# A change to a kernel

A Trainium2 kernel in raw Bass. Each change is traced through the code before it is run; then its result is given, and at the end why.

## The reference

~~~python
import numpy as np
import jax
import jax.numpy as jnp
def _softmax(x, axis=-1):
    return jax.nn.softmax(x, axis=axis)
def _gelu(x):
    return jax.nn.gelu(x, approximate=True)
def _silu(x):
    return jax.nn.silu(x)
def _sigmoid(x):
    return jax.nn.sigmoid(x)
def _layernorm(x, axis=-1, eps=1e-05):
    m = jnp.mean(x, axis=axis, keepdims=True)
    v = jnp.var(x, axis=axis, keepdims=True)
    return (x - m) / jnp.sqrt(v + eps)
def _scatter_add(tgt, idx, src, axis=0):
    return tgt.at[idx].add(src)
def _segment_sum(src, seg, n):
    return jax.ops.segment_sum(src, seg, n)
kernel_name = 'mk_gnn_resnorm_d2_gnn_r8_18dec5'
def setup_inputs(seed: int=0):
    np.random.seed(seed)
    _w = jnp.asarray
    def _rec_inputs():
        import jax
        import jax.numpy as jnp
        _gk = jax.random.key(seed)
        x = 0.0001712 + 1 * jax.random.normal(jax.random.fold_in(_gk, 1), (12500, 16), jnp.float32)
        src = jax.random.randint(jax.random.fold_in(_gk, 2), (400000,), 0, 12500, jnp.int32)
        dst = jax.random.randint(jax.random.fold_in(_gk, 3), (400000,), 0, 12500, jnp.int32)
        _o = jnp.argsort(dst, stable=True)
        src = src[_o]
        dst = dst[_o]
        edge_attr_16 = 2.32446e-05 + 1 * jax.random.normal(jax.random.fold_in(_gk, 12), (400000, 16), jnp.float32)
        edge_type_8 = jax.random.randint(jax.random.fold_in(_gk, 13), (400000,), 0, 8, jnp.int32)
        return (x, src, dst, edge_attr_16, edge_type_8)
    x, src, dst, edge_attr_16, edge_type_8 = _rec_inputs()
    def _L0_gnn_setup():
        import jax, jax.numpy as jnp
        import numpy as np
        N_NODES = 6250
        N_EDGES = 62500
        IN_F = 16
        OUT_F = 16
        E_DIM = 16
        key = jax.random.key(seed)
        k1, k2, k3, k4, k5 = jax.random.split(key, 5)
        feat = jax.random.normal(k1, (N_NODES, IN_F), dtype=jnp.float32)
        efeat = jax.random.normal(k2, (N_EDGES, E_DIM), dtype=jnp.float32)
        W_e = jax.random.normal(k3, (E_DIM, IN_F * OUT_F), dtype=jnp.float32) * (1.0 / np.sqrt(E_DIM))
        b_e = jnp.zeros((IN_F * OUT_F,), dtype=jnp.float32)
        bias = jnp.zeros((OUT_F,), dtype=jnp.float32)
        src = jax.random.randint(k4, (N_EDGES,), 0, N_NODES, dtype=jnp.int32)
        dst = jax.random.randint(k5, (N_EDGES,), 0, N_NODES, dtype=jnp.int32)
        return {'feat': feat, 'efeat': efeat, 'W_e': W_e, 'b_e': b_e, 'bias': bias, 'src': src, 'dst': dst}
    _L0_gnn_all = _L0_gnn_setup()
    _L0_gnn_in = {k: v for k, v in _L0_gnn_all.items() if k in ('W_e', 'b_e', 'bias')}
    del _L0_gnn_all
    def _L1_gnn_setup():
        import jax, jax.numpy as jnp
        import numpy as np
        N_NODES = 12500
        N_EDGES = 125000
        MSG_DIM = 16
        HID_DIM = 16
        N_EDGE_TYPE = 8
        key = jax.random.key(seed)
        ks = jax.random.split(key, 9)
        features = jax.random.normal(ks[0], (N_NODES, HID_DIM), dtype=jnp.float32)
        edge_src = jax.random.randint(ks[1], (N_EDGES,), 0, N_NODES, dtype=jnp.int32)
        edge_dst = jax.random.randint(ks[2], (N_EDGES,), 0, N_NODES, dtype=jnp.int32)
        edge_type = jax.random.randint(ks[3], (N_EDGES,), 0, N_EDGE_TYPE, dtype=jnp.int32)
        edge_emb = jax.random.normal(ks[4], (N_EDGE_TYPE, MSG_DIM * HID_DIM), dtype=jnp.float32) * 0.1
        s = 1.0 / np.sqrt(HID_DIM)
        w_ih = jax.random.uniform(ks[5], (3 * HID_DIM, MSG_DIM), minval=-s, maxval=s, dtype=jnp.float32)
        w_hh = jax.random.uniform(ks[6], (3 * HID_DIM, HID_DIM), minval=-s, maxval=s, dtype=jnp.float32)
        b_ih = jax.random.uniform(ks[7], (3 * HID_DIM,), minval=-s, maxval=s, dtype=jnp.float32)
        b_hh = jax.random.uniform(ks[8], (3 * HID_DIM,), minval=-s, maxval=s, dtype=jnp.float32)
        return {'features': features, 'edge_src': edge_src, 'edge_dst': edge_dst, 'edge_type': edge_type, 'edge_emb': edge_emb, 'w_ih': w_ih, 'w_hh': w_hh, 'b_ih': b_ih, 'b_hh': b_hh}
    _L1_gnn_all = _L1_gnn_setup()
    _L1_gnn_in = {k: v for k, v in _L1_gnn_all.items() if k in ('edge_emb', 'w_ih', 'w_hh', 'b_ih', 'b_hh')}
    del _L1_gnn_all
    return {'x': x, 'src': src, 'dst': dst, 'edge_attr_16': edge_attr_16, 'edge_type_8': edge_type_8, 'L0_gnn_W_e': _L0_gnn_in['W_e'], 'L0_gnn_b_e': _L0_gnn_in['b_e'], 'L0_gnn_bias': _L0_gnn_in['bias'], 'L1_gnn_edge_emb': _L1_gnn_in['edge_emb'], 'L1_gnn_w_ih': _L1_gnn_in['w_ih'], 'L1_gnn_w_hh': _L1_gnn_in['w_hh'], 'L1_gnn_b_ih': _L1_gnn_in['b_ih'], 'L1_gnn_b_hh': _L1_gnn_in['b_hh']}
def reference(x, src, dst, edge_attr_16, edge_type_8, L0_gnn_W_e, L0_gnn_b_e, L0_gnn_bias, L1_gnn_edge_emb, L1_gnn_w_ih, L1_gnn_w_hh, L1_gnn_b_ih, L1_gnn_b_hh):
    import jax
    import jax.numpy as jnp
    def _L0_gnn_ref(feat, efeat, W_e, b_e, bias, src, dst):
        import jax, jax.numpy as jnp
        import numpy as np
        N_NODES = 6250
        N_EDGES = 62500
        IN_F = 16
        OUT_F = 16
        E_DIM = 16
        E = efeat.shape[0]
        N, in_f = feat.shape
        out_f = bias.shape[0]
        ew = (efeat @ W_e + b_e).reshape(E, in_f, out_f)
        msg = jnp.einsum('ei,eio->eo', feat[src], ew)
        summed = jax.ops.segment_sum(msg, dst, num_segments=N)
        cnt = jax.ops.segment_sum(jnp.ones((E,), feat.dtype), dst, num_segments=N)
        neigh = summed / jnp.maximum(cnt, 1.0)[:, None]
        return neigh + bias
    def _L1_gnn_ref(features, edge_src, edge_dst, edge_type, edge_emb, w_ih, w_hh, b_ih, b_hh):
        import jax, jax.numpy as jnp
        import numpy as np
        N_NODES = 12500
        N_EDGES = 125000
        MSG_DIM = 16
        HID_DIM = 16
        N_EDGE_TYPE = 8
        n_nodes = features.shape[0]
        A = edge_emb[edge_type].reshape(-1, MSG_DIM, HID_DIM)
        h_src = features[edge_src]
        msg = jnp.einsum('emh,eh->em', A, h_src)
        m = jax.ops.segment_sum(msg, edge_dst, num_segments=n_nodes)
        gi = m @ w_ih.T + b_ih
        gh = features @ w_hh.T + b_hh
        i_r, i_z, i_n = jnp.split(gi, 3, axis=-1)
        h_r, h_z, h_n = jnp.split(gh, 3, axis=-1)
        r = jax.nn.sigmoid(i_r + h_r)
        z = jax.nn.sigmoid(i_z + h_z)
        n = jnp.tanh(i_n + r * h_n)
        h_new = (1.0 - z) * n + z * features
        return h_new
    x = _layernorm(x + _L0_gnn_ref(x, edge_attr_16, L0_gnn_W_e, L0_gnn_b_e, L0_gnn_bias, src, dst), axis=-1)
    x = _layernorm(x + _L1_gnn_ref(x, src, dst, edge_type_8, L1_gnn_edge_emb, L1_gnn_w_ih, L1_gnn_w_hh, L1_gnn_b_ih, L1_gnn_b_hh), axis=-1)
    return x
_drawn_inputs = setup_inputs
def setup_inputs(seed=0):
    import zlib
    import numpy as np
    out = dict(_drawn_inputs(seed))
    spreads = {'L0_gnn_b_e': (0.0, 0.1), 'L0_gnn_bias': (0.0, 0.1)}
    factors = {}
    for name, (base, spread) in spreads.items():
        noise = np.random.default_rng([zlib.crc32(name.encode()), seed]).standard_normal(out[name].shape)
        drawn = base * np.exp(spread * noise) if base else spread * noise
        out[name] = jnp.asarray(drawn.astype(out[name].dtype))
    for name, factor in factors.items():
        out[name] = (out[name] * factor).astype(out[name].dtype)
    return out
~~~

## The kernel

This version passes the check below. Lines that stand in the diff are not repeated here, as marked.

~~~python
import concourse.bass as bass
from concourse import mybir
P = 128
F = 16
K2 = F * F
ALU = mybir.AluOpType
# ... lines 7 to 18 stand in the diff
    NB = E // BLK
    assert NB * BLK == E and NB % 2 == 1 and NB <= P and T * F == P
    R = 125
    C = N // R
    assert R * C == N
    ZW = K2 + 1 + F
# ... lines 25 to 30 stand in the diff
    h_dram = nc.dram_tensor("h_rows", [N, F], F32, kind="Internal").ap()
    span_dram = nc.dram_tensor("block_span", [NB, 2], I32, kind="Internal").ap()
    from contextlib import ExitStack
    with ExitStack() as ctx:
        def sb(name, shape, dt=F32):
            return ctx.enter_context(nc.sbuf_tensor(name, shape, dt))[tuple(slice(None) for _ in shape)]
        def ps(name, shape):
            return ctx.enter_context(nc.psum_tensor(name, shape, F32))[tuple(slice(None) for _ in shape)]
# ... lines 39 to 46 stand in the diff
        eab = [sb(f"eab{b}", [P, G, F]) for b in range(2)]
# ... lines 48 to 54 stand in the diff
        ones_row = sb("ones_row", [1, NB])
        win_f = sb("win_f", [1, NB])
        win_sum = sb("win_sum", [1, NB + 1])
        win_first = sb("win_first", [1, NB + 1], I32)
        lo_i = sb("lo_i", [P, NB, 2], I32)
        lo_f = sb("lo_f", [P, NB])
        col_i = sb("col_i", [P, P], I32)
        col_f = sb("col_f", [P, P])
        ident = sb("ident", [P, P])
        sumS = sb("sumS", [P, ZW])
        sumT = sb("sumT", [P, 3, P])
        W0 = sb("W0", [P, 3, F + 1])
        A1 = sb("A1", [P, ROWS1])
        gate_w = sb("gate_w", [ROWS1, GC])
# ... lines 69 to 77 stand in the diff
        psT = ps("psT", [P, PB])
        psR = ps("psR", [P, PB])
        psN = ps("psN", [P, 5, PB])
        s_w = sem("s_w")
        s_w0z = sem("s_w0z")
        s_const = sem("s_const")
        s_colf = sem("s_colf")
        s_dr = sem("s_dr")
        s_v = sem("s_v")
        s_span = sem("s_span")
        s_var = sem("s_var")
        s_spd = sem("s_spd")
        s_spr = sem("s_spr")
        s_meta = sem("s_meta")
        s_init = sem("s_init")
        s_agg = [sem(f"s_agg{k}") for k in range(2)]
        s_nt = sem("s_nt")
        s_nv = sem("s_nv")
        s_a = sem("s_a")
        s_h = sem("s_h")
        s_hd = sem("s_hd")
        s_ht = sem("s_ht")
        s_hc = sem("s_hc")
        s_g = sem("s_g")
# ... lines 102 to 162 stand in the diff
            sp.dma_start(A1[:, AGG1:ROWS1], A_t).then_inc(s_w, 16)
            sp.dma_start(gate_w[0:F, 0:2 * F], w_hhT[:, 0:2 * F]).then_inc(s_w, 16)
            sp.dma_start(gate_w[0:F, 3 * F:GC], w_hhT[:, 2 * F:3 * F]).then_inc(s_w, 16)
            sp.dma_start(gate_w[F:F + 1, 0:3 * F], b_ih).then_inc(s_w, 16)
            sp.dma_start(gate_w[F + 1:F + 2, 0:2 * F], b_hh[:, 0:2 * F]).then_inc(s_w, 16)
            sp.dma_start(gate_w[F + 1:F + 2, 3 * F:GC], b_hh[:, 2 * F:3 * F]).then_inc(s_w, 16)
            sp.dma_start(gate_w[AGG1:ROWS1, 0:3 * F], w_ihT).then_inc(s_w, 16)
            sp.dma_start(bias_b[:], bias[0, :].partition_broadcast(R)).then_inc(s_w, 16)
            sp.dma_start(xn[:], x.rearrange("(r c) f -> r c f", c=C)).then_inc(s_w, 16)
# ... lines 172 to 196 stand in the diff
                            ).then_inc(l["got"][buf][j], 16)
                for_each_block(pool, body)
            pool.iota(col_i[:], [[1, P]], base=0, channel_multiplier=0).then_inc(s_const, 1)
            pool.memset(ident[:], 0.0).then_inc(s_const, 1)
# ... lines 201 to 206 stand in the diff
        @block.scalar
# ... lines 208 to 232 stand in the diff
            act.activation(st[2][:], st[1][:], ACT.Sqrt, bias=eps[:, 0:1], scale=1.0 / F).then_inc(s_a, 1)
            for g in range(C // 4):
                act.wait_ge(s_ht, g + 1)
                v = nodeT[0:2 * F, 0:N].rearrange("f (r c) -> f c r", c=C)[:, 4 * g:4 * g + 4, :]
                act.copy(v, psN[0:2 * F, g % 5, 0:4 * R].rearrange("f (c r) -> f c r", r=R)).then_inc(s_hc, 1)
            evacuate(1)
            for g in range(n_gate):
                c0, c1 = 8 * g, min(8 * g + 8, C)
                act.wait_ge(s_g, g + 1)
                act.activation(rz[:, c0:c1, :],
                               psN[0:R, g % 5, 0:GC * (c1 - c0)].rearrange("r (c k) -> r c k", k=GC)[:, :, 0:2 * F],
                               ACT.Sigmoid).then_inc(s_sig, 1)
                act.wait_ge(s_gn, 2 * g + 2)
                act.activation(ya[:, c0:c1, :], ya[:, c0:c1, :], ACT.Tanh).then_inc(s_a, 1)
            act.wait_ge(s_var, 2)
            act.activation(st[2][:], st[1][:], ACT.Sqrt, bias=eps[:, 0:1], scale=1.0 / F).then_inc(s_a, 1)
        @block.tensor
        def _(pe):
# ... lines 251 to 281 stand in the diff
            sums(0)
            pe.wait_ge(s_agg[0], 1)
            for g in range(5):
                for c in range(20 * g, 20 * g + 20):
                    t = pe.transpose(psN[0:R, g, (c - 20 * g) * (F + 1):(c - 20 * g + 1) * (F + 1)],
                                     cols(nodeT[0:F + 1, :], c), ident[0:F + 1, 0:F + 1])
                t.then_inc(s_nt, 1)
            pe.wait_ge(s_h, 1)
            for g in range(C // 4):
                if g >= 5:
                    pe.wait_ge(s_hc, g - 4)
                for c in range(4 * g, 4 * g + 4):
# ... lines 294 to 302 stand in the diff
                    pe.wait_ge(s_gn, 2 * (g - 4))
                for c in range(8 * g, min(8 * g + 8, C)):
                    t = pe.matmul(psN[0:R, g % 5, (c - 8 * g) * GC:(c - 8 * g + 1) * GC],
                                  cols(nodeT, c), gate_w[:], start=True, stop=True)
                t.then_inc(s_g, 1)
        @block.vector
        def _(dve):
            steps = [0]
            def step(ins):
                steps[0] += 1
                ins.then_inc(s_v, 1)
                dve.wait_ge(s_v, steps[0])
            def bc(t, n):
                return t.unsqueeze(2).to_broadcast([t.shape[0], t.shape[1], n])
# ... lines 317 to 332 stand in the diff
                        dve.tensor_tensor(typ_hot[:], col_f[:, 0:T].unsqueeze(1).to_broadcast([P, G, T]),
                                          bc(typ[buf], T), ALU.is_equal).then_inc(l["hot"], 1)
# ... lines 335 to 363 stand in the diff
                step(dve.tensor_tensor(yb[:], ya[:], bc(st[0], F), ALU.subtract))
# ... lines 365 to 406 stand in the diff
            for g in range(5):
                dve.wait_ge(s_nt, g + 1)
                v = psN[0:R, g, 0:20 * (F + 1)].rearrange("r (c f) -> r c f", f=F + 1)
                cs = slice(20 * g, 20 * g + 20)
                step(dve.tensor_scalar(st[0][:, cs], v[:, :, F], 1.0, None, ALU.max))
                step(dve.reciprocal(st[0][:, cs], st[0][:, cs]))
                step(dve.tensor_tensor(ya[:, cs, :], v[:, :, 0:F], bc(st[0][:, cs], F), ALU.mult))
            step(dve.tensor_tensor(ya[:], ya[:], xn[:], ALU.add))
            centre_and_square()
# ... lines 416 to 422 stand in the diff
                v = psN[0:R, g % 5, 0:GC * (c1 - c0)].rearrange("r (c k) -> r c k", k=GC)
                dve.wait_ge(s_sig, g + 1)
                dve.tensor_tensor(ya[:, c0:c1, :], rz[:, c0:c1, 0:F], v[:, :, 3 * F:GC], ALU.mult).then_inc(s_gn, 1)
                dve.wait_ge(s_gn, 2 * g + 1)
                dve.tensor_tensor(ya[:, c0:c1, :], ya[:, c0:c1, :], v[:, :, 2 * F:3 * F], ALU.add).then_inc(s_gn, 1)
            dve.wait_ge(s_a, 1 + n_gate)
            hv = h[:, :, 0:F]
            step(dve.tensor_tensor(yb[:], hv, ya[:], ALU.subtract))
            step(dve.tensor_tensor(yb[:], yb[:], rz[:, :, F:2 * F], ALU.mult))
            step(dve.tensor_tensor(ya[:], ya[:], hv, ALU.add))
            step(dve.tensor_tensor(ya[:], ya[:], yb[:], ALU.add))
            centre_and_square()
            dve.wait_ge(s_a, 2 + n_gate)
            step(dve.reciprocal(st[3][:], st[2][:]))
            dve.tensor_tensor(yb[:], yb[:], bc(st[3], F), ALU.mult).then_inc(s_out, 1)
_INS = ["x", "src", "dst", "edge_attr_16", "edge_type_8", "W_e", "b_e", "bias", "A_t", "w_ihT", "w_hhT", "b_ih", "b_hh"]
def kernel(x, src, dst, edge_attr_16, edge_type_8, L0_gnn_W_e, L0_gnn_b_e, L0_gnn_bias, L1_gnn_edge_emb,
           L1_gnn_w_ih, L1_gnn_w_hh, L1_gnn_b_ih, L1_gnn_b_hh):
    import numpy as np
    import concourse.bacc as bacc
    from concourse.bass_utils import run_bass_kernel_spmd
    n_types = L1_gnn_edge_emb.shape[0]
    given = dict(
        x=x, src=src, dst=dst, edge_attr_16=edge_attr_16, edge_type_8=edge_type_8,
        W_e=np.asarray(L0_gnn_W_e).reshape(K2, F), b_e=np.asarray(L0_gnn_b_e).reshape(F, F),
        bias=np.asarray(L0_gnn_bias).reshape(1, F),
        A_t=np.asarray(L1_gnn_edge_emb).reshape(n_types, F, F).transpose(0, 2, 1).reshape(n_types * F, F),
        w_ihT=np.asarray(L1_gnn_w_ih).T, w_hhT=np.asarray(L1_gnn_w_hh).T,
        b_ih=np.asarray(L1_gnn_b_ih).reshape(1, 3 * F), b_hh=np.asarray(L1_gnn_b_hh).reshape(1, 3 * F))
    nc = bacc.Bacc("TRN2", target_bir_lowering=False, num_devices=1)
    arrays, args = {}, []
    for name in _INS:
        a = np.ascontiguousarray(given[name])
        arrays[f"in_{name}"] = a
        args.append(nc.dram_tensor(f"in_{name}", a.shape, mybir.dt.from_np(a.dtype), kind="ExternalInput").ap())
    args.append(nc.dram_tensor("out_0", x.shape, F32, kind="ExternalOutput").ap())
    build(nc, *args)
    r = run_bass_kernel_spmd(nc, [arrays], core_ids=[0])
    return r.results[0]["out_0"]
~~~

## The check

Each version is built for the chip and then run in the instruction-level simulator with its race detector on. The run must end, and the outputs must be finite and agree with the reference within bounds. A version can fail by a data race, a semaphore race, a deadlock, NaN or inf, wrong values, a read of memory that it has not written, or a refusal by the build. The simulator fills memory that was never written with NaN and refuses most reads of bytes that still belong to an earlier tile.

## Change 1, to the kernel above

~~~diff
--- before.py
+++ after.py
@@ -7,12 +7,18 @@
 ACT = mybir.ActivationFunctionType
 AX = mybir.AxisListType
 F32 = mybir.dt.float32
+F32R = mybir.dt.float32r
 I32 = mybir.dt.int32
 G = 25
-CH = 5
-NCH = G // CH
+H_PE = (5, 7)
+NCH = 5
+TC = 8
+HALF = TC // 2
 BLK = P * G
 LOG_P = 7
+def chunk_cols(k):
+    gp = G - H_PE[k]
+    return [gp * j // (NCH - 1) for j in range(NCH)] + [G]
 def build(nc, x, src, dst, ea, etype, W_e, b_e, bias, A_t, w_ihT, w_hhT, b_ih, b_hh, out):
     N, E = x.shape[0], src.shape[0]
     T = A_t.shape[0] // F
@@ -25,6 +31,8 @@
     NPAD = N + P
     AGG1 = 32
     ROWS1 = AGG1 + F
+    NG = -(-N // (TC * P))
+    HM = max(H_PE)
     n_gate = -(-C // 8)
     GC = 4 * F
     PB = 512
@@ -39,8 +47,19 @@
         def sem(name):
             return ctx.enter_context(nc.semaphore(name))
         nodeT = sb("nodeT", [ROWS1, NPAD])
-        z = [sb(f"z{b}", [P, G, ZW]) for b in range(2)]
+        z_mem = [sb(f"z{b}", [P, G * ZW]) for b in range(2)]
+        z = [m.rearrange("p (g c) -> p g c", c=ZW) for m in z_mem]
         onehot = sb("onehot", [P, G, P])
+        srcb = [sb(f"srcb{b}", [P, HM * P], I32) for b in range(2)]
+        src_mod = sb("src_mod", [P, HM * P], I32)
+        pick = sb("pick", [P, HALF, HM * P], F32R)
+        chunk_node_i = sb("chunk_node_i", [P, TC], I32)
+        chunk_node = sb("chunk_node", [P, TC])
+        table = sb("table", [P, TC, NG, F])
+        table_p = [sb(f"table_{n}", [P, TC * NG * F], F32R) for n in ("hi", "lo")]
+        grp = sb("grp", [P, HM], I32)
+        grp_hot = sb("grp_hot", [P, HM, NG])
+        cand = sb("cand", [P, HM, NG, F])
         xs = [sb(f"xs{b}", [P, G, F]) for b in range(2)]
         idx = [sb(f"idx{b}", [P, G], I32) for b in range(2)]
         dstb = [sb(f"dstb{b}", [P, G], I32) for b in range(2)]
@@ -48,7 +67,7 @@
         typ = [sb(f"typ{b}", [P, G], I32) for b in range(2)]
         typ_hot = sb("typ_hot", [P, G, T])
         rel = sb("rel", [P, G])
-        dst_rows = sb("dst_rows", [NB, BLK], I32)
+        dst_rows = z_mem[0][0:NB, 0:BLK].bitcast(I32)
         span = sb("span", [NB, 2], I32)
         span_hi = sb("span_hi", [NB, 1], I32)
         span_row = sb("span_row", [1, NB, 2], I32)
@@ -69,9 +88,8 @@
         bias_b = sb("bias_b", [R, F])
         xn = sb("xn", [R, C, F])
         h = sb("h", [R, C, 2 * F])
-        ya = sb("ya", [R, C, F])
-        yb = sb("yb", [R, C, F])
-        rz = sb("rz", [R, C, 2 * F])
+        ya, yb = (z_mem[1][0:R, k * C * F:(k + 1) * C * F].rearrange("r (c f) -> r c f", f=F) for k in range(2))
+        rz = z_mem[1][0:R, 2 * C * F:4 * C * F].rearrange("r (c f) -> r c f", f=2 * F)
         st = [sb(f"st{k}", [R, C]) for k in range(4)]
         eps = sb("eps", [R, 1])
         psM = ps("psM", [P, PB])
@@ -102,61 +120,99 @@
         s_sig = sem("s_sig")
         s_gn = sem("s_gn")
         s_out = sem("s_out")
+        s_tab = [sem(f"s_tab{k}") for k in range(2)]
+        s_split = sem("s_split")
         s_turn = sem("s_turn")
         s_done = sem("s_done")
         L = []
         for k in range(2):
             L.append(dict(
                 inp=[sem(f"l{k}_in{b}") for b in range(2)],
-                got=[[sem(f"l{k}_got{b}_{j}") for j in range(NCH)] for b in range(2)],
+                srcb=[sem(f"l{k}_srcb{b}") for b in range(2)],
+                got=[[sem(f"l{k}_got{b}_{j}") for j in range(NCH - 1)] for b in range(2)],
+                picked=sem(f"l{k}_picked"), mod=sem(f"l{k}_mod"), pick=sem(f"l{k}_pick"), cand=sem(f"l{k}_cand"),
+                grp=sem(f"l{k}_grp"), hot_g=sem(f"l{k}_hot_g"), mask=sem(f"l{k}_mask"), sel=sem(f"l{k}_sel"),
                 z=sem(f"l{k}_z"), x=sem(f"l{k}_x"), hot=sem(f"l{k}_hot"), rel=sem(f"l{k}_rel"),
                 match=sem(f"l{k}_match"), mm=sem(f"l{k}_mm"), mS=sem(f"l{k}_mS"),
                 tp=sem(f"l{k}_tp"), tS=sem(f"l{k}_tS"), res=sem(f"l{k}_res"), acc=sem(f"l{k}_acc")))
         CREDIT = 2 * NCH
         def cols(t, c):
             return t[:, c:N:C]
-        def for_each_block(eng, body):
-            with eng.Fori(0, NB // 2) as i:
+        def for_each_block(eng, body, peeled=1):
+            n = (NB - peeled) // 2
+            with eng.Fori(0, n) as i:
                 for b in range(2):
                     body(2 * i + b, b, i)
-            body(NB - 1, 0, NB // 2)
+            for b in range(2 * n, NB):
+                body(b, b % 2, b // 2)
         def windows_of(eng, b):
             n_win = eng.value_load(span_row[0:1, bass.ds(b, 1), 1:2].rearrange("p a b -> p (a b)"),
                                    min_val=1, max_val=(N - 1) // P + 1)
             first = eng.value_load(win_first[0:1, bass.ds(b, 1)], min_val=0, max_val=NB * P)
             return first, n_win
+        def windows_in_all(eng):
+            return eng.value_load(win_first[0:1, NB:NB + 1], min_val=1, max_val=NB * P)
         def for_each_window(eng, first, n_win, body):
             with eng.Fori(0, n_win) as q:
                 body(first + q, q)
         block = ctx.enter_context(nc.Block())
         @block.sync
         def _(sp):
-            blk = lambda a, b: a[bass.ds(b * BLK, BLK)].rearrange("(p g) -> p g", g=G)
+            def split(k, b, a, t, s):
+                gp, e0 = G - H_PE[k], b * BLK
+                pat = "(p g) -> p g" if len(a.shape) == 1 else "(p g) f -> p g f"
+                sp.dma_start(t[:, 0:gp], a[bass.ds(e0, P * gp)].rearrange(pat, p=P)).then_inc(s, 16)
+                sp.dma_start(t[:, gp:G], a[bass.ds(e0 + P * gp, P * H_PE[k])].rearrange(pat, p=P)).then_inc(s, 16)
             def load(k, b, buf):
                 s = L[k]["inp"][buf]
-                sp.dma_start(idx[buf][:], blk(src, b)).then_inc(s, 16)
-                sp.dma_start(dstb[buf][:], blk(dst, b)).then_inc(s, 16)
-                if k == 0:
-                    sp.dma_start(eab[buf][:], ea[bass.ds(b * BLK, BLK), :].rearrange("(p g) f -> p g f", g=G)).then_inc(s, 16)
-                else:
-                    sp.dma_start(typ[buf][:], blk(etype, b)).then_inc(s, 16)
+                split(k, b, src, idx[buf], s)
+                split(k, b, dst, dstb[buf], s)
+                split(k, b, *((ea, eab[buf]) if k == 0 else (etype, typ[buf])), s)
+            def load_srcb(k, b, buf):
+                n = P * H_PE[k]
+                sp.dma_start(srcb[buf][:, 0:n], src[bass.ds(b * BLK + BLK - n, n)].partition_broadcast(P)).then_inc(
+                    L[k]["srcb"][buf], 16)
+            def first_loads(k):
+                load(k, 0, 0)
+                load_srcb(k, 0, 0)
+                load(k, 1, 1)
+                load_srcb(k, 1, 1)
+            def load_table(k, rows):
+                whole = N // (TC * P)
+                for c in range(TC):
+                    sp.dma_start(table[:, c, 0:whole, :],
+                                 rows[0:whole * TC * P, :].rearrange("(g c p) f -> p c g f", c=TC, p=P)[:, c]).then_inc(s_tab[k], 16)
+                n0, c = whole * TC * P, 0
+                while n0 < N:
+                    m = min(P, N - n0)
+                    sp.dma_start(table[0:m, c, whole, :], rows[n0:n0 + m, :]).then_inc(s_tab[k], 16)
+                    n0, c = n0 + m, c + 1
             def edge_loads(k):
-                used = L[k]["z"]
-                with sp.Fori(0, NB // 2 - 1) as i:
+                l = L[k]
+                sp.wait_ge(l["mod"], 1)
+                load_srcb(k, 2, 0)
+                def more(b, buf, with_srcb):
+                    sp.wait_ge(l["z"], CREDIT + NCH * (b + 1))
+                    load(k, b + 2, buf)
+                    if with_srcb:
+                        load_srcb(k, b + 3, 1 - buf)
+                with sp.Fori(0, (NB - 3) // 2) as i:
                     for buf in range(2):
-                        sp.wait_ge(used, CREDIT + NCH * (2 * i + buf + 1))
-                        load(k, 2 * i + buf + 2, buf)
-                sp.wait_ge(used, CREDIT + NCH * (NB - 2))
-                load(k, NB - 1, 0)
-            load(0, 0, 0)
-            load(0, 1, 1)
-            sp.dma_start(dst_rows[:], dst.rearrange("(b e) -> b e", e=BLK)).then_inc(s_dr, 16)
+                        more(2 * i + buf, buf, True)
+                more(NB - 3, 0, False)
+            first_loads(0)
+            rows = dst.rearrange("(b e) -> b e", e=BLK)
+            nb16 = NB // 16 * 16
+            sp.dma_start(dst_rows[0:nb16, :], rows[0:nb16, :]).then_inc(s_dr, 16)
+            sp.dma_start(dst_rows[nb16:NB, :], rows[nb16:NB, :]).then_inc(s_dr, 16)
+            sp.wait_ge(s_init, 1)
+            load_table(0, x)
             sp.wait_ge(s_span, 1)
             sp.dma_start(span_dram, span[:]).then_inc(s_spd, 16)
             sp.wait_ge(s_spd, 16)
             sp.dma_start(span_row[:], span_dram.rearrange("(a b) c -> a b c", a=1)).then_inc(s_spr, 16)
             sp.dma_start(lo_i[:], span_dram.partition_broadcast(P)).then_inc(s_spr, 16)
-            sp.wait_ge(s_w0z, 3)
+            sp.wait_ge(s_w0z, 1)
             sp.dma_start(W0[:, 0, 0:F], W_e[0:P, :]).then_inc(s_w, 16)
             sp.dma_start(W0[:, 1, 0:F], W_e[P:2 * P, :]).then_inc(s_w, 16)
             sp.dma_start(W0[1:1 + F, 2, 0:F], b_e).then_inc(s_w, 16)
@@ -172,25 +228,28 @@
             edge_loads(0)
             sp.wait_ge(s_h, 1)
             sp.dma_start(h_dram.rearrange("(r c) f -> r c f", c=C), h[:, :, 0:F]).then_inc(s_hd, 16)
-            load(1, 0, 0)
-            load(1, 1, 1)
+            first_loads(1)
+            sp.wait_ge(s_hd, 16)
+            load_table(1, h_dram)
             edge_loads(1)
             sp.wait_ge(s_out, 1)
             sp.dma_start(out.rearrange("(r c) f -> r c f", c=C), yb[:]).then_inc(s_done, 16)
             sp.wait_ge(s_done, 16)
+        N_TAB = 16 * (TC + -(-(N % (TC * P)) // P))
         N_W = 12 * 16
         @block.gpsimd
         def _(pool):
             def gathers(k, table):
                 l = L[k]
+                cut = chunk_cols(k)
                 def body(b, buf, r):
-                    pool.wait_ge(l["inp"][buf], 48 * (r + 1))
+                    pool.wait_ge(l["inp"][buf], 96 * (r + 1))
                     if k == 0:
                         pool.wait_ge(l["x"], b + 1)
-                    for j in range(NCH):
+                    for j in range(NCH - 1):
                         pool.wait_ge(l["z"], NCH * b + j + 1)
                         pool.sem_inc(s_turn)
-                        for g in range(j * CH, j * CH + CH):
+                        for g in range(cut[j], cut[j + 1]):
                             pool.indirect_dma_start(
                                 xs[buf][:, g, :], None, table,
                                 bass.IndirectOffsetOnAxis(ap=idx[buf][:, g:g + 1], axis=0),
@@ -201,6 +260,7 @@
             pool.wait_ge(s_const, 2)
             pool.affine_select(out=ident[:], in_=ident[:], compare_op=ALU.not_equal, fill=1.0, base=0,
                                pattern=[[-1, P]], channel_multiplier=1).then_inc(s_const, 1)
+            pool.iota(chunk_node_i[:], [[P, TC]], base=0, channel_multiplier=1).then_inc(s_const, 1)
             gathers(0, x)
             pool.wait_ge(s_hd, 16)
             gathers(1, h_dram)
@@ -208,25 +268,29 @@
         def _(act):
             def evacuate(k):
                 l = L[k]
+                cut = chunk_cols(k)
+                def sums_to_rows(w):
+                    act.wait_ge(l["tp"], w + 1)
+                    if k == 0:
+                        act.copy(sumT[0:F + 1, 2, :], psT[0:F + 1, 2 * P:3 * P]).then_inc(l["tS"], 1)
+                        act.copy(sumT[:, 0:2, :].rearrange("p a b -> p (a b)"), psT[:, 0:2 * P]).then_inc(l["tS"], 1)
+                    else:
+                        act.copy(sumT[:, 0, :], psT[:, 0:P]).then_inc(l["tS"], 2)
                 def body(b, buf, r):
                     if k == 0:
-                        for j in range(NCH):
-                            act.wait_ge(l["got"][buf][j], 16 * CH * (r + 1))
+                        for j in range(NCH - 1):
+                            act.wait_ge(l["got"][buf][j], 16 * (cut[j + 1] - cut[j]) * (r + 1))
+                        act.wait_ge(l["sel"], b + 1)
                         act.copy(z[buf][:, :, K2 + 1:ZW], xs[buf][:]).then_inc(l["x"], 1)
                     def window(w, q):
-                        act.wait_ge(l["mm"], w + 1)
+                        sums_to_rows(w)
+                        act.wait_ge(l["mm"], w + 2)
                         W = ZW if k == 0 else P
                         act.copy(sumS[:, 0:W], psM[:, 0:W]).then_inc(l["mS"], 1)
-                        act.wait_ge(l["tp"], w + 1)
-                        if k == 0:
-                            act.copy(sumT[0:F + 1, 2, :], psT[0:F + 1, 2 * P:3 * P]).then_inc(l["tS"], 1)
-                            act.copy(sumT[:, 0:2, :].rearrange("p a b -> p (a b)"), psT[:, 0:2 * P]).then_inc(l["tS"], 1)
-                        else:
-                            act.copy(sumT[:, 0, :], psT[:, 0:P]).then_inc(l["tS"], 2)
                     for_each_window(act, *windows_of(act, b), window)
                 for_each_block(act, body)
+                sums_to_rows(windows_in_all(act))
             act.sem_inc(L[0]["x"], 2)
-            act.wait_ge(s_init, 2)
             act.wait_ge(s_meta, 1)
             evacuate(0)
             act.wait_ge(s_var, 1)
@@ -251,31 +315,61 @@
             def sums(k):
                 l = L[k]
                 W = ZW if k == 0 else P
+                H = H_PE[k]
+                def pick_rows(b):
+                    pe.wait_ge(l["cand"], b + 1)
+                    for half in range(2):
+                        for c in range(HALF):
+                            pe.wait_ge(l["pick"], TC * b + half * HALF + c + 1)
+                            cc = half * HALF + c
+                            for t in range(H):
+                                for part in range(2):
+                                    first = cc == 0 and part == 0
+                                    mm = pe.matmul(psN[:, t // 2, t % 2 * NG * F:(t % 2 + 1) * NG * F],
+                                                   pick[:, c, t * P:(t + 1) * P],
+                                                   table_p[part][:, cc * NG * F:(cc + 1) * NG * F],
+                                                   start=first and t % 2 == 0, stop=(cc == TC - 1 and part == 1),
+                                                   skip_group_check=True)
+                            mm.then_inc(l["picked"], 1)
+                def flush_transposes(w):
+                    pe.wait_ge(l["mS"], w + 1)
+                    if k == 0:
+                        for c in range(2):
+                            pe.transpose(psT[:, c * P:c * P + P], sumS[:, c * P:c * P + P], ident[:])
+                        pe.transpose(psT[0:F + 1, 2 * P:3 * P], sumS[:, K2:ZW], ident[:]).then_inc(l["tp"], 1)
+                    else:
+                        pe.transpose(psT[:, 0:P], sumS[:, 0:P], ident[:]).then_inc(l["tp"], 1)
+                def flush_result(w):
+                    pe.wait_ge(l["tS"], 2 * w + 2)
+                    pe.wait_ge(l["acc"], w + 2)
+                    if k == 0:
+                        for c in range(2):
+                            pe.matmul(psR[0:F + 1, 0:P], W0[:, c, :], sumT[:, c, :], start=(c == 0), stop=False)
+                        pe.matmul(psR[0:F + 1, 0:P], W0[0:F + 1, 2, :], sumT[0:F + 1, 2, :],
+                                  start=False, stop=True).then_inc(l["res"], 1)
+                    else:
+                        pe.matmul(psR[0:ROWS1, 0:P], A1[:], sumT[:, 0, :], start=True, stop=True).then_inc(l["res"], 1)
                 def body(b, buf, r):
                     if k == 0:
                         pe.wait_ge(l["x"], b + 3)
                     def window(w, q):
+                        flush_transposes(w)
                         pe.wait_ge(l["match"], w + 1)
                         for g in range(G):
                             mm = pe.matmul(psM[:, 0:W], onehot[:, g, :], z[buf][:, g, 0:W],
                                            start=(g == 0), stop=(g == G - 1))
                         mm.then_inc(l["mm"], 1)
-                        pe.wait_ge(l["mS"], w + 1)
-                        if k == 0:
-                            for c in range(2):
-                                pe.transpose(psT[:, c * P:c * P + P], sumS[:, c * P:c * P + P], ident[:])
-                            pe.transpose(psT[0:F + 1, 2 * P:3 * P], sumS[:, K2:ZW], ident[:]).then_inc(l["tp"], 1)
-                            pe.wait_ge(l["tS"], 2 * w + 2)
-                            for c in range(2):
-                                pe.matmul(psR[0:F + 1, 0:P], W0[:, c, :], sumT[:, c, :], start=(c == 0), stop=False)
-                            pe.matmul(psR[0:F + 1, 0:P], W0[0:F + 1, 2, :], sumT[0:F + 1, 2, :],
-                                      start=False, stop=True).then_inc(l["res"], 1)
-                        else:
-                            pe.transpose(psT[:, 0:P], sumS[:, 0:P], ident[:]).then_inc(l["tp"], 1)
-                            pe.wait_ge(l["tS"], 2 * w + 2)
-                            pe.matmul(psR[0:ROWS1, 0:P], A1[:], sumT[:, 0, :], start=True, stop=True).then_inc(l["res"], 1)
+                        flush_result(w)
                     for_each_window(pe, *windows_of(pe, b), window)
-                for_each_block(pe, body)
+                    if not (isinstance(b, int) and b + 2 >= NB):
+                        pick_rows(b + 2)
+                pe.wait_ge(s_split, k + 1)
+                pick_rows(0)
+                pick_rows(1)
+                for_each_block(pe, body, peeled=3)
+                w = windows_in_all(pe)
+                flush_transposes(w)
+                flush_result(w)
             pe.wait_ge(s_const, 3)
             pe.wait_ge(s_w, N_W)
             pe.wait_ge(s_meta, 1)
@@ -294,9 +388,9 @@
                     t = pe.transpose(psN[0:2 * F, g % 5, (c - 4 * g) * R:(c - 4 * g + 1) * R],
                                      h[:, c, :], ident[0:R, 0:R])
                 t.then_inc(s_ht, 1)
+            pe.wait_ge(s_hc, C // 4)
             sums(1)
             pe.wait_ge(s_agg[1], 1)
-            pe.wait_ge(s_hc, C // 4)
             for g in range(n_gate):
                 if g >= 5:
                     pe.wait_ge(s_sig, g - 4)
@@ -317,16 +411,54 @@
             def aggregate(k):
                 l = L[k]
                 p0, p1 = (0, F + 1) if k == 0 else (AGG1, ROWS1)
-                at = dve.alloc_register(f"window_at{k}")
-                dve.reg_mov(at, 0)
-                def add_window(w):
+                H, cut = H_PE[k], chunk_cols(k)
+                gp = G - H
+                at1, at2 = (dve.alloc_register(f"window_at{k}_{j}") for j in range(2))
+                dve.reg_mov(at1, 0)
+                dve.reg_mov(at2, 0)
+                def add_window(w, at):
                     dve.wait_ge(l["res"], w + 1)
                     dve.wait_ge(l["acc"], w + 1)
                     v = nodeT[p0:p1, bass.ds(dve.snap(at, min_val=0, max_val=N - 1), P)]
-                    dve.tensor_tensor(v, v, psR[p0:p1, 0:P], ALU.add).then_inc(l["acc"], 1)
+                    return dve.tensor_tensor(v, v, psR[p0:p1, 0:P], ALU.add).then_inc(l["acc"], 1)
+                def source_mod(b, buf, r):
+                    dve.wait_ge(l["srcb"][buf], 16 * (r + 1))
+                    dve.tensor_scalar(src_mod[:, 0:H * P], srcb[buf][:, 0:H * P], TC * P - 1, None,
+                                      ALU.bitwise_and).then_inc(l["mod"], 1)
+                    dve.wait_ge(l["mod"], b + 1)
+                def pick_columns(b, half):
+                    for c in range(HALF):
+                        dve.wait_ge(l["picked"], TC * b + half * HALF + c + 1)
+                        dve.tensor_scalar(pick[:, c, 0:H * P], src_mod[:, 0:H * P],
+                                          chunk_node[:, half * HALF + c:half * HALF + c + 1], None,
+                                          ALU.is_equal).then_inc(l["pick"], 1)
+                def select_rows(b, buf, r):
+                    dve.wait_ge(l["inp"][buf], 96 * (r + 1))
+                    dve.tensor_scalar(grp[:, 0:H], idx[buf][:, gp:G], LOG_P + 3, None,
+                                      ALU.arith_shift_right).then_inc(l["grp"], 1)
+                    dve.wait_ge(l["grp"], b + 1)
+                    dve.tensor_tensor(grp_hot[:, 0:H, :], col_f[:, 0:NG].unsqueeze(1).to_broadcast([P, H, NG]),
+                                      bc(grp[:, 0:H], NG), ALU.is_equal).then_inc(l["hot_g"], 1)
+                    dve.wait_ge(l["hot_g"], b + 1)
+                    dve.wait_ge(l["picked"], HALF + TC * (b + 1))
+                    two = 2 * NG
+                    for t0, t1 in ((0, H // 2 * 2), (H // 2 * 2, H)):
+                        if t1 > t0:
+                            nbank, m = -(-(t1 - t0) // 2), min(t1 - t0, 2) * NG
+                            last = dve.tensor_tensor(
+                                cand[:, t0:t1].rearrange("p t g f -> p (t g) f").rearrange("p (k m) f -> p k m f", m=m),
+                                psN[:, t0 // 2:t0 // 2 + nbank, 0:m * F].rearrange("p k (m f) -> p k m f", f=F),
+                                grp_hot[:, t0:t1].rearrange("p t g -> p (t g)").rearrange("p (k m) -> p k m", m=m)
+                                .unsqueeze(3).to_broadcast([P, nbank, m, F]), ALU.mult)
+                    last.then_inc(l["cand"], 1)
+                    dve.wait_ge(l["cand"], b + 2)
+                    if k == 0:
+                        dve.wait_ge(l["x"], b + 1)
+                    dve.tensor_reduce(xs[buf][:, gp:G, :], cand[:, 0:H].rearrange("p t g f -> p t f g"),
+                                      AX.X, ALU.add).then_inc(l["sel"], 1)
                 def body(b, buf, r):
                     first, n_win = windows_of(dve, b)
-                    dve.wait_ge(l["inp"][buf], 48 * (r + 1))
+                    dve.wait_ge(l["inp"][buf], 96 * (r + 1))
                     dve.wait_ge(l["rel"], b + first + 1)
                     dve.tensor_scalar(rel[:], dstb[buf][:], lo_f[:, bass.ds(b, 1)], None, ALU.subtract).then_inc(l["rel"], 1)
                     if k == 1:
@@ -335,29 +467,53 @@
                         dve.wait_ge(l["hot"], b + 1)
                     coef, n = (eab[buf], F) if k == 0 else (typ_hot, T)
                     for j in range(NCH):
-                        g = slice(j * CH, j * CH + CH)
-                        dve.wait_ge(l["got"][buf][j], 16 * CH * (r + 1))
+                        g, m = slice(cut[j], cut[j + 1]), cut[j + 1] - cut[j]
+                        if j < NCH - 1:
+                            dve.wait_ge(l["got"][buf][j], 16 * m * (r + 1))
+                        else:
+                            dve.wait_ge(l["sel"], b + 1)
                         dve.tensor_tensor(
                             z[buf][:, g, 0:n * F].rearrange("p g (k i) -> p g k i", i=F),
-                            coef[:, g, :].unsqueeze(3).to_broadcast([P, CH, n, F]),
-                            xs[buf][:, g, :].unsqueeze(2).to_broadcast([P, CH, n, F]), ALU.mult).then_inc(l["z"], 1)
+                            coef[:, g, :].unsqueeze(3).to_broadcast([P, m, n, F]),
+                            xs[buf][:, g, :].unsqueeze(2).to_broadcast([P, m, n, F]), ALU.mult).then_inc(l["z"], 1)
                     lo = dve.value_load(span_row[0:1, bass.ds(b, 1), 0:1].rearrange("p a b -> p (a b)"),
                                         min_val=0, max_val=N - 1)
                     def window(w, q):
-                        add_window(w)
-                        dve.reg_mov(at, lo + q * P)
+                        dve.wait_ge(l["mm"], w + 1)
                         dve.wait_ge(l["rel"], b + w + 2)
-                        dve.tensor_tensor(onehot[:], col_f[:].unsqueeze(1).to_broadcast([P, G, P]),
+                        dve.tensor_tensor(onehot[:].bitcast(F32), col_f[:].unsqueeze(1).to_broadcast([P, G, P]),
                                           bc(rel, P), ALU.is_equal).then_inc(l["match"], 1)
                         dve.wait_ge(l["match"], w + 1)
                         dve.tensor_scalar(rel[:], rel[:], float(P), None, ALU.subtract).then_inc(l["rel"], 1)
+                        add_window(w, at2)
+                        dve.reg_mov(at2, dve.snap(at1, min_val=0, max_val=N - 1))
+                        dve.reg_mov(at1, lo + q * P)
                     for_each_window(dve, first, n_win, window)
-                for_each_block(dve, body)
-                last = dve.value_load(win_first[0:1, NB:NB + 1], min_val=1, max_val=NB * P)
-                dve.wait_ge(l["res"], last + 1)
-                dve.wait_ge(l["acc"], last + 1)
-                v = nodeT[p0:p1, bass.ds(dve.snap(at, min_val=0, max_val=N - 1), P)]
-                dve.tensor_tensor(v, v, psR[p0:p1, 0:P], ALU.add).then_inc(s_agg[k], 1)
+                    more = not (isinstance(b, int) and b + 2 >= NB)
+                    if more:
+                        source_mod(b + 2, buf, r + 1)
+                        pick_columns(b + 2, 0)
+                    if not (isinstance(b, int) and b + 1 >= NB):
+                        select_rows(b + 1, 1 - buf, r + buf)
+                    if more:
+                        pick_columns(b + 2, 1)
+                dve.wait_ge(s_tab[k], N_TAB)
+                rows = table[:].rearrange("p c g f -> p (c g f)")
+                step(dve.tensor_copy(table_p[0][:], rows))
+                step(dve.tensor_tensor(table_p[1][:], rows, table_p[0][:], ALU.subtract))
+                dve.sem_inc(s_split, 1)
+                for b in range(2):
+                    source_mod(b, b, 0)
+                    pick_columns(b, 0)
+                    pick_columns(b, 1)
+                    if b == 0:
+                        select_rows(0, 0, 0)
+                for_each_block(dve, body, peeled=3)
+                last = windows_in_all(dve)
+                add_window(last, at2)
+                add_window(last + 1, at1)
+                dve.wait_ge(l["acc"], last + 3)
+                dve.sem_inc(s_agg[k], 1)
             def centre_and_square():
                 step(dve.tensor_reduce(st[0][:], ya[:], AX.X, ALU.add))
                 step(dve.tensor_scalar(st[0][:], st[0][:], 1.0 / F, None, ALU.mult))
@@ -365,42 +521,50 @@
                 step(dve.tensor_tensor(ya[:], yb[:], yb[:], ALU.mult))
                 step(dve.tensor_reduce(st[1][:], ya[:], AX.X, ALU.add))
                 dve.sem_inc(s_var, 1)
-            dve.wait_ge(s_dr, 16)
-            step(dve.tensor_reduce(span[:, 0:1], dst_rows[:], AX.X, ALU.min))
-            step(dve.tensor_reduce(span_hi[:], dst_rows[:], AX.X, ALU.max))
-            dve.tensor_tensor(span_hi[:], span_hi[:], span[:, 0:1], ALU.subtract).then_inc(s_init, 1)
-            dve.wait_ge(s_init, 1)
-            dve.tensor_scalar(span_hi[:], span_hi[:], LOG_P, None, ALU.arith_shift_right).then_inc(s_init, 1)
-            dve.wait_ge(s_init, 2)
-            step(dve.tensor_scalar(span[:, 1:2], span_hi[:], 1.0, None, ALU.add))
-            dve.sem_inc(s_span, 1)
-            dve.memset(W0[:], 0.0).then_inc(s_w0z, 1)
-            dve.wait_ge(s_w0z, 1)
-            dve.memset(W0[0:1, 2, F:F + 1], 1.0).then_inc(s_w0z, 1)
+            for l in L:
+                dve.sem_inc(l["z"], CREDIT)
+                dve.sem_inc(l["picked"], HALF)
+                dve.sem_inc(l["cand"], 1)
+                dve.sem_inc(l["mm"], 1)
+                dve.sem_inc(l["acc"], 1)
+                dve.sem_inc(l["rel"], 1)
+            step(dve.memset(table[:], 0.0))
+            dve.sem_inc(s_init, 1)
+            step(dve.memset(W0[:], 0.0))
+            step(dve.memset(W0[0:1, 2, F:F + 1], 1.0))
             dve.memset(A1[:], 0.0)
-            dve.memset(gate_w[:], 0.0).then_inc(s_w0z, 1)
+            step(dve.memset(gate_w[:], 0.0))
+            dve.sem_inc(s_w0z, 1)
             dve.memset(ones_row[:], 1.0)
             dve.memset(win_sum[:], 0.0)
             dve.memset(eps[:], 1e-5)
             dve.memset(h[:], 0.0)
             dve.memset(nodeT[:], 0.0)
+            step(dve.memset(sumS[:], 0.0))
             step(dve.memset(psR[:], 0.0))
-            for b in range(2):
-                dve.memset(z[b][:, :, K2:K2 + 1], 1.0)
             step(dve.memset(h[:, :, F:F + 2], 1.0))
-            dve.wait_ge(s_spr, 32)
-            dve.tensor_copy(win_f[:], span_row[0:1, :, 1])
-            dve.tensor_copy(lo_f[:], lo_i[:, :, 0])
             dve.wait_ge(s_const, 1)
             step(dve.tensor_copy(col_f[:], col_i[:]))
+            dve.wait_ge(s_const, 4)
+            step(dve.tensor_copy(chunk_node[:], chunk_node_i[:]))
+            dve.wait_ge(s_dr, 32)
+            step(dve.tensor_reduce(span[:, 0:1], dst_rows[:], AX.X, ALU.min))
+            step(dve.tensor_reduce(span_hi[:], dst_rows[:], AX.X, ALU.max))
+            step(dve.tensor_tensor(span_hi[:], span_hi[:], span[:, 0:1], ALU.subtract))
+            step(dve.tensor_scalar(span_hi[:], span_hi[:], LOG_P, None, ALU.arith_shift_right))
+            step(dve.tensor_scalar(span[:, 1:2], span_hi[:], 1.0, None, ALU.add))
+            dve.sem_inc(s_span, 1)
+            for b in range(2):
+                step(dve.memset(z[b][:, :, K2:K2 + 1], 1.0))
+            dve.wait_ge(s_spr, 32)
+            step(dve.tensor_copy(win_f[:], span_row[0:1, :, 1]))
+            step(dve.tensor_copy(lo_f[:], lo_i[:, :, 0]))
             step(dve.tensor_tensor_scan(win_sum[:, 1:NB + 1], ones_row[:], win_f[:], 0.0, ALU.mult, ALU.add))
             step(dve.tensor_copy(win_first[:], win_sum[:]))
             dve.sem_inc(s_meta, 1)
-            for l in L:
-                dve.sem_inc(l["z"], CREDIT)
+            for l in L[0:1]:
                 dve.sem_inc(l["res"], 1)
-                dve.sem_inc(l["acc"], 1)
-                dve.sem_inc(l["rel"], 1)
+                dve.sem_inc(l["mS"], 1)
             aggregate(0)
             dve.wait_ge(s_w, N_W)
             step(dve.tensor_tensor(xn[:], xn[:], bias_b[:].unsqueeze(1).to_broadcast([R, C, F]), ALU.add))
@@ -416,7 +580,10 @@
             dve.wait_ge(s_a, 1)
             step(dve.reciprocal(st[3][:], st[2][:]))
             dve.tensor_tensor(h[:, :, 0:F], yb[:], bc(st[3], F), ALU.mult).then_inc(s_h, 1)
+            step(dve.memset(sumS[:], 0.0))
             step(dve.memset(psR[:], 0.0))
+            dve.sem_inc(L[1]["res"], 1)
+            dve.sem_inc(L[1]["mS"], 1)
             aggregate(1)
             for g in range(n_gate):
                 c0, c1 = 8 * g, min(8 * g + 8, C)
~~~

### Trace

1. Hunks in order.
 - Constants: `F32R`, `H_PE = (5, 7)`, `NCH = 5`, `TC = 8`, `chunk_cols`.
 - Sizes: `NG`, `HM`.
 - SBUF: `z_mem` as flat memory, new `srcb`, `src_mod`, `pick`, `table`, `table_p`, `grp`, `grp_hot`, `cand`. `dst_rows` aliases `z_mem[0]`; `ya`, `yb`, `rz` alias `z_mem[1]`.
 - Semaphores: `s_tab`, `s_split` and the per-layer `srcb`, `picked`, `mod`, `pick`, `cand`, `grp`, `hot_g`, `mask`, `sel`.
 - Sync engine: loads split into head and tail columns, a broadcast source list, and a node table.
 - GpSimd: gathers only the first `gp` columns; new `iota`.
 - ScalarE and TensorE: the window pipeline is delayed by a stage; `pick_rows` uses PSUM `psN` banks 0 to 3.
 - VectorE: `source_mod`, `pick_columns`, `select_rows`, a two-stage `at1`/`at2`, and a reordered preamble.

2. Sizes. N = 12500, E = 400000, BLK = 3200, NB = 125, C = 100, R = 125, ZW = 273, NG = ceil(12500/1024) = 13. `z_mem` holds 6825 floats; `ya`, `yb`, `rz` need 6400 and `dst_rows` needs 3200. Both fit.

3. SBUF space per partition, in bytes: nodeT 50512, z 54600, onehot 12800, srcb 7168, src_mod 3584, pick 14336, chunk nodes 64, table 6656, table_p 13312, grp, grp_hot and cand 6216, xs 3200, idx and dstb 400, eab 3200, typ, typ_hot and rel 1100, span tensors and rows through lo_f 4520, col and ident 1536, sumS and sumT 2628, weights and bias 716, xn 6400, h 12800, st and eps 1604. The sum is 207352. The Trainium skill's SBUF page leaves about 208 KiB, so about 5,500 bytes remain. It fits. PSUM is 3 + 5 = 8 banks.

4. Does the alias of `z_mem[0]` hold? `dst_rows` is read by two stepped reduces, and only later does `step(dve.memset(z[b][:, :, K2:K2 + 1], 1.0))` write there. The first products come in `aggregate(0)`. Layer 1 reads `z[buf][:, g, 0:W]` with W = 128, so the ones column that `ya` destroys in `z_mem[1]` is not needed again. The alias is safe.

5. Table DMA count. `whole` = 12, giving 8 DMAs; the tail of 212 rows gives m = 128 and 84. That is 10 DMAs, 160 increments. `N_TAB` = 16·(8 + ceil(212/128)) = 160. They agree. Rows not loaded are zero, since `step(dve.memset(table[:], 0.0))` precedes `s_init`.

6. Window pipeline. Start values: mm 1, acc 1, res 1, mS 1. At w = 0 TensorE transposes on mS 1, ScalarE copies on tp 1, VectorE writes `onehot` on mm 1, TensorE multiplies, and VectorE's `add_window(0)` needs res 1 and acc 1 and raises acc to 2. `flush_result(0)` waits acc 2 and raises res to 2. ScalarE waits mm 2 and raises mS to 2. At w, psR holds window w−2 and `at2` holds its column. At the end, with `last` = W, `add_window(W)` needs res W+1, `flush_result(W)` needs acc W+2, and `add_window(W+1)` needs res W+2; `acc` then reaches W+3. No cycle appears.

7. Pick credits. `picked` starts at 4. Block 0, half 0 waits 1 to 4; half 1 waits 5 to 8, which TensorE's first four groups supply. `select_rows(0)` waits 12 = 4 + 8. TensorE's block 1 waits cand 2, which `select_rows(0)` gives. In body 0, `pick_columns(2, 0)` waits 17 to 20 = 4 + 16, available; `select_rows(1)` raises cand to 3 and TensorE's `pick_rows(2)` goes on. Middle trip b = 61: `picked` for block 63 starts at wait 505, and blocks up to 62 give 4 + 504 = 508. Last trips: `peeled=3` gives blocks 0 to 121 in the loop, then 122 (picks 124), 123 (selects 124), 124 (none). The chain closes.

8. Loads. Each block has six DMAs, 96 increments, matched by `96 * (r + 1)`. `more(b)` overwrites `srcb[1 - buf]` with block b+3 after the products of block b; `source_mod(b + 1)` ran in body b−1 (for b = 0, ahead of the first body), earlier. The buffer is free.

9. PSUM bits in `pick_rows`. Tiles t and t+1 share bank t//2 at columns 0 and 208, and 416 fits in 512. `start=first and t % 2 == 0` clears the bank's bits once; the odd tile's first write finds clear bits and overwrites, as the skill's PSUM page describes. Both parts then accumulate. The arithmetic is sound.

10. Which node does each product choose? `chunk_node[p, c]` = p + 128c, and `src_mod` is source & 1023. The table row at `[p, c, g]` is node 1024g + 128c + p, so the one nonzero entry picks the right candidates, and `grp` = source >> 10 picks g. This is right provided both belong to the same edge.

11. Do they? `load_srcb` takes the last n = 128·H sources linearly, so `srcb` column m is tail edge m. `source_mod` and `pick_columns` keep that order. The stationary operand is `pick[:, c, t * P:(t + 1) * P]`, and the output partition p is its column p. So `psN[p, tile t]` describes tail edge 128t + p.

12. The other side: `split` writes `t[:, gp:G]` from `a[bass.ds(e0 + P * gp, P * H_PE[k])].rearrange(pat, p=P)` with `pat = "(p g) -> p g"`. Partition p, column gp + t then holds tail edge p·H + t. With H = 5, p = 1, t = 0: `idx`, `dstb` and `eab` hold tail edge 5, while psN holds edge 1. At p = 0, t = 1: edge 1 against edge 128. Only a few pairs, such as p = 0, t = 0, agree.

13. Could a later step permute it back? `select_rows` takes `grp` from `idx[buf][:, gp:G]`, multiplies psN at the same (p, t), and writes `xs[buf][:, gp:G, :]` at the same (p, t). The product uses `coef[:, g, :]`, and `onehot` uses `rel` from `dstb`, both in the p·H + t order. Nothing permutes. A tail edge receives the feature row of node (group of its own source, remainder of another edge's source).

14. Are these values finite? Mismatched pairs give existing rows, or zero rows where the table is padded. All psN candidates are written. So 5 of 25 edge columns in layer 0 and 7 of 25 in layer 1 carry an unrelated node's features. Each node averages about 32 edges in layer 0, so the mean moves by a large fraction and the layer norm does not hide it. No NaN arises, since `eps` and the maximum with 1.0 remain.

15. Operand legality. The `cand` multiply takes one PSUM tensor and one SBUF tensor, with two banks' worth of step in a free dimension; TensorE's writes are complete by the `picked` wait. `pick` and `table_p` are written as `F32R` by VectorE and read by TensorE in that type. The bitwise and is int32 in and out. No GpSimd operand is in PSUM. Nothing here stops the build.

16. Weighing: counts, aliases and space close, and the run should end. The certain fault on every schedule is the tail edge order, linear tiles of 128 in `pick_rows` against p·H + t in `split`. The forecast is finite but wrong output.

Verdict before the run: it gives wrong values (chance of passing: 4 in 100).

### Result

The version gave wrong values.

~~~text
output 0 (12500, 16): relative error 4.307e-01 (under 2e-2 is asked for); farthest at (6791, 1): 1.9339609146118164 for -2.048184871673584
~~~

## Trying a fix

Steps 11 to 13 found it: in `pick_rows` psN row p of tile t holds tail edge 128t + p, while `split` puts edge p·H + t there. That explains the finite relative error of 4.307e-01 in output 0. A repair must align them; striding the stationary columns leaves every DMA contiguous.

~~~diff
--- before.py
+++ after.py
@@ -327,5 +327,5 @@
                                     first = cc == 0 and part == 0
                                     mm = pe.matmul(psN[:, t // 2, t % 2 * NG * F:(t % 2 + 1) * NG * F],
-                                                   pick[:, c, t * P:(t + 1) * P],
+                                                   pick[:, c, t:H * P:H],
                                                    table_p[part][:, cc * NG * F:(cc + 1) * NG * F],
                                                    start=first and t % 2 == 0, stop=(cc == TC - 1 and part == 1),
~~~

Column p of the strided operand is tail edge p·H + t, and the slice has exactly 128 columns for H = 5 and 7, so psN matches `idx`, `dstb` and the coefficients. Both layers share the line. No count, wait or byte total changes. The new risk is a strided F32R stationary operand, though `cols(nodeT, c)` already strides one in float32; a small rounding fault could also have been hidden. A pass is likely. Chance of passing: 91 in 100.

The patched version passed the check.

The pass bears out the cause: with stride H the index maps agree in both layers, so the patch cures the fault. It adds no wait and gives up no part of the change. Loading the tails of all three lists in 128t + p order would be another place. The try's "leaves every DMA contiguous" is wrong: `w_hhT[:, 0:2 * F]` already reads a column slice; the patch leaves every DMA unchanged. The patched version was not run on a chip.

## Why change 1 failed

The deciding rule comes from the code: index maps of the same edges must agree at every operand they meet in. Before the change one order, element p·G + g at partition p and column g, held for all of a block's lists (through `blk`, and through the same pattern written out for `ea`), and each row was gathered through `idx` into the same (partition, column) of `xs`, so no second order existed. A chip would compute the same wrong features; that is not run.

The trace in hindsight. The forecast of the trace was right, and steps 11 to 13 decided it. Step 15 is false in "two banks' worth of step": the outer free dimension of the `psN` operand steps one bank (PB = 512 floats), and its count `nbank` for the first multiply is 2 in layer 0 (H = 5) but 3 in layer 1 (H = 7). Other numbers recount: 207352 bytes, 160 table increments, 96 per block load, and the `picked` waits 505 against 508. The result settles that the run ends with finite output, as steps 6, 7 and 14 expected. The pass of the patched version shows no second fault.

To carry over. When a change computes part of a gather by matmul from a separately loaded index list, write the item held at (partition, column) for the matmul output and for every tensor multiplied with it, and compare one pair off the origin, such as p = 1, t = 0.
